# A change to a kernel

A Trainium2 kernel in raw Bass. Each change is traced through the code before it is run; then its result is given, and at the end why.

## The inputs

From the reference program:

~~~python
kernel_name = 'mk_seq_preln_d1_jaxref_r4_d73c2d'
_drawn_inputs = setup_inputs
def setup_inputs(seed: int=0):
    np.random.seed(seed)
    _w = jnp.asarray
    def _L0_attn_setup():
        import jax, jax.numpy as jnp
        import numpy as np
        D_MODEL = 256
        NUM_HEADS = 16
        B, S = (1, 1024)
        key = jax.random.key(seed)
        kx, kq, kk, kv, ko = jax.random.split(key, 5)
        std = (1.0 / D_MODEL) ** 0.5
        def trunc(k):
            return std * jax.random.truncated_normal(k, -3.0, 3.0, (D_MODEL, D_MODEL), dtype=jnp.float32)
        return {'x': jax.random.normal(kx, (B, S, D_MODEL), dtype=jnp.float32), 'W_Q': trunc(kq), 'W_K': trunc(kk), 'W_V': trunc(kv), 'W_O': trunc(ko)}
    _L0_attn_in = _L0_attn_setup()
    def _L0_ffn_setup():
        import jax, jax.numpy as jnp
        import numpy as np
        HIDDEN = 256
        MOE_FF = 128
        SHARED_FF = 704
        NUM_EXPERTS = 16
        TOP_K = 2
        NORM_TOPK = True
        key = jax.random.key(seed)
        ks = jax.random.split(key, 8)
        s = 0.02
        return {'layer_input': jax.random.normal(ks[0], (1, 512, HIDDEN), dtype=jnp.float32), 'gate_w': jax.random.normal(ks[1], (NUM_EXPERTS, HIDDEN), dtype=jnp.float32) * s, 'w_gate_up': jax.random.normal(ks[2], (NUM_EXPERTS, HIDDEN, 2 * MOE_FF), dtype=jnp.float32) * s, 'w_down': jax.random.normal(ks[3], (NUM_EXPERTS, MOE_FF, HIDDEN), dtype=jnp.float32) * s, 'shared_w_gate': jax.random.normal(ks[4], (SHARED_FF, HIDDEN), dtype=jnp.float32) * s, 'shared_w_up': jax.random.normal(ks[5], (SHARED_FF, HIDDEN), dtype=jnp.float32) * s, 'shared_w_down': jax.random.normal(ks[6], (HIDDEN, SHARED_FF), dtype=jnp.float32) * s, 'shared_gate_w': jax.random.normal(ks[7], (1, HIDDEN), dtype=jnp.float32) * s}
    _L0_ffn_in = _L0_ffn_setup()
    _d = {'L0_attn_x': _L0_attn_in['x'], 'L0_attn_W_Q': _L0_attn_in['W_Q'], 'L0_attn_W_K': _L0_attn_in['W_K'], 'L0_attn_W_V': _L0_attn_in['W_V'], 'L0_attn_W_O': _L0_attn_in['W_O'], 'L0_ffn_gate_w': _L0_ffn_in['gate_w'], 'L0_ffn_w_gate_up': _L0_ffn_in['w_gate_up'], 'L0_ffn_w_down': _L0_ffn_in['w_down'], 'L0_ffn_shared_w_gate': _L0_ffn_in['shared_w_gate'], 'L0_ffn_shared_w_up': _L0_ffn_in['shared_w_up'], 'L0_ffn_shared_w_down': _L0_ffn_in['shared_w_down'], 'L0_ffn_shared_gate_w': _L0_ffn_in['shared_gate_w']}
    _x0 = _d['L0_attn_x']
    _d['L0_attn_x'] = jax.random.normal(jax.random.fold_in(jax.random.key(seed), 1), (8, 512, 256), dtype=_x0.dtype)
    del _x0
    return _d
def setup_inputs(seed=0):
    import zlib
    import numpy as np
    out = dict(_drawn_inputs(seed))
    spreads = {}
    factors = {'L0_ffn_gate_w': 7.261,
     'L0_ffn_w_gate_up': 6.734,
     'L0_ffn_w_down': 6.73,
     'L0_ffn_shared_w_gate': 4.117,
     'L0_ffn_shared_w_up': 4.06,
     'L0_ffn_shared_w_down': 4.078,
     'L0_ffn_shared_gate_w': 8.0}
    for name, (base, spread) in spreads.items():
        noise = np.random.default_rng([zlib.crc32(name.encode()), seed]).standard_normal(out[name].shape)
        drawn = base * np.exp(spread * noise) if base else spread * noise
        out[name] = jnp.asarray(drawn.astype(out[name].dtype))
    for name, factor in factors.items():
        out[name] = (out[name] * factor).astype(out[name].dtype)
    return out
~~~

## The kernel

This version passes the check below. Parts that the changes do not touch are left out, as marked.

~~~python
import concourse.bass as bass
from concourse import mybir
from contextlib import ExitStack
P = 128
B, S, D = 8, 512, 256
H, DH = 16, 16
DK = D // P
TB = S // P
NT = B * TB
HU = 8
GH = 4
UNITS = H // HU
GROUPS = HU // GH
STRIP = P // GH
E = 16
# ... lines 16 to 51 left out
def steps_of(kind):
    before = kind in ("full", "eighth", "last")
    this = kind in ("first", "full", "eighth")
    after = kind in ("first", "full")
# ... lines 56 to 70 left out
    steps += only(before, ("x2T", 0), ("x2T", 1), ("L", 0), ("L", 1))
# ... lines 72 to 75 left out
class Work:
    def __init__(self, it, kind):
        self.steps, self.kind = steps_of(kind), kind
# ... lines 79 to 81 left out
    def amount(steps, what):
# ... lines 83 to 86 left out
        if what == "chain":
# ... lines 88 to 91 left out
    def base(self, what):
        if self.kind == "start":
            return 0
        base = self.amount(steps_of("start"), what)
        if self.kind == "first":
            return base
        full, eighth = (self.amount(steps_of(k), what) for k in ("full", "eighth"))
        base += self.amount(steps_of("first"), what)
        if self.kind == "last":
            return base + (B - 2) * full + eighth
        return (self.it - 1) * full + base
    def before(self, what, kind, which):
        return self.base(what) + self.amount(self.steps[:self.steps.index((kind, which))], what)
    def upto(self, what, kind, which):
        return self.base(what) + self.amount(self.steps[:self.steps.index((kind, which)) + 1], what)
# ... lines 107 to 111 left out
    def needed(self, kind, which):
# ... lines 113 to 115 left out
        return [] if self.kind == "start" else [(e, self.base(e)) for e in ("act", "dve")]
assert Work.amount(steps_of("full"), "ready") % WORK_BANKS == 0
def is_number(value, *which):
    return isinstance(value, int) and value in which
class Chain:
    def __init__(self, engine, sem, base=0):
        self.engine, self.sem, self.base, self.n = engine, sem, base, 0
    def step(self, instruction):
        instruction.then_inc(self.sem, 1)
        self.n += 1
    def wait(self):
        self.engine.wait_ge(self.sem, self.base + self.n)
class Ticks(Chain):
# ... lines 129 to 131 left out
    def start(self, base):
        self.base, self.n = base, 0
    def tick(self):
        self.wait()
        self.step(self.tiny())
def exact_product(pe, out, stationary, moving, start, stop):
    (s_hi, s_lo), (m_hi, m_lo) = stationary, moving
# ... lines 139 to 145 stand in the diff
        return ctx.enter_context(nc.sbuf_tensor(name, shape, dt))
    def ps(name, shape):
        return ctx.enter_context(nc.psum_tensor(name, shape, f32))
    def sem(name):
        return ctx.enter_context(nc.semaphore(name))
    wstage = sb("wstage", [P, 4, DK, D], f32)
# ... lines 152 to 158 stand in the diff
    zeros = sb("zeros", [P, 4, D], f32)
    xb = sb("xb", [P, TB, D], f32)
    xn = sb("xn", [P, TB, D], f32)
    xT_hi = sb("xT_hi", [P, DK, S], f32r)
    xT_lo = sb("xT_lo", [P, DK, S], f32r)
    qk_sb = sb("qk_sb", [P, 2, 2, S], f32r)
    q_st = [sb(f"q_st{u}", [P, HU, S], f32r) for u in range(UNITS)]
    k_st = [sb(f"k_st{u}", [P, HU, S], f32r) for u in range(UNITS)]
# ... lines 167 to 169 left out
    max_row = [sb(f"max_row{u}", [HU, S], f32r) for u in range(UNITS)]
    o_raw = sb("o_raw", [P, 2, S], f32)
    inverse = sb("inverse", [P, TB, GH], f32)
    o_tok = sb("o_tok", [P, TB, D], f32)
    oT_hi, oT_lo = sb("oT_hi", [P, DK, S], f32r), sb("oT_lo", [P, DK, S], f32r)
    xres = sb("xres", [P, TB, D], f32)
    x1 = sb("x1", [P, TB, D], f32)
    xn2 = sb("xn2", [P, TB, D], f32)
    x2T = sb("x2T", [P, DK, S], f32)
# ... lines 179 to 183 left out
    ps_o = ps("ps_o", [P, S])
    ps_w = ps("ps_w", [P, WORK_BANKS, BANK])
    weights_in, gates_in = sem("weights_in"), sem("gates_in")
    stack_made = [sem(f"stack_made{u}") for u in range(UNITS)]
    zeros_made, weights_split = sem("zeros_made"), sem("weights_split")
# ... lines 189 to 201 left out
    dve_chain, pool_chain, dve_ticks, pool_ticks = (sem(n) for n in ("dve_chain", "pool_chain", "dve_ticks", "pool_ticks"))
    x_v = x.rearrange("b (t p) d -> b p t d", p=P)
    x1_v = x1_dram.rearrange("(b t p) d -> b p t d", b=B, p=P)
    xn2_v = xn2_dram.rearrange("(b t p) d -> b p t d", b=B, p=P)
# ... lines 206 to 210 left out
    def iterations(engine, body):
        body(0, "first")
        with engine.Fori(1, B - 1) as it:
            body(it, "full")
        body(B - 1, "eighth")
        body(B, "last")
    def has(kind):
        return kind in ("full", "eighth", "last"), kind != "last", kind in ("first", "full")
# ... lines 219 to 221 left out
    block = ctx.enter_context(nc.Block())
    @block.sync
    def _(sp):
        sp.dma_start(xb[:, :, :], batch(x_v, 0)).then_inc(x_in, 16)
        for n, w in enumerate((wq, wk, wv, wo)):
            sp.dma_start(wstage[:, n], w).then_inc(weights_in, 16)
        sp.dma_start(gates_sb[:, :, :], gates).then_inc(gates_in, 16)
        def stack_out_of_sbuf(w, u):
            sp.wait_ge(freed["dve"], w.freed("K", u)[1])
            for op in range(2):
                sp.dma_start(qk_dram[u, op], qk_sb[:, op].bitcast(f32)).then_inc(stack_out, 16)
# ... lines 233 to 246 left out
        def body(it, kind):
            w = Work(it, kind)
            before, this, after = has(kind)
# ... lines 250 to 259 left out
            if kind == "first":
                sp.wait_ge(zeros_made, 1)
                for n in range(MOE_TILES // 4):
                    sp.dma_start(xg_dram[n * 4:(n + 1) * 4].rearrange("t p d -> p t d"), zeros[:, :, :]).then_inc(zero_rows_out, 16)
            if before:
# ... lines 265 to 267 left out
                sp.dma_start(batch(xn2_v, it - 1), xn2[:, :, :]).then_inc(xn2_out, 16)
# ... lines 269 to 277 left out
        sp.wait_ge(x1_out, 16 * (B + 1))
        sp.wait_ge(xn2_out, 16 * (B + 1))
        sp.wait_ge(zero_rows_out, 16 * (MOE_TILES // 4))
    @block.gpsimd
    def _(pool):
# ... lines 283 to 291 left out
        first.wait()
        for m in (ident, ident16):
            first.step(pool.affine_select(out=m[:, :], in_=m[:, :], compare_op=ALU.not_equal, fill=1.0, base=0,
                                          pattern=[[-1, P]], channel_multiplier=1))
        first.step(pool.affine_select(out=mask16[:, :], in_=mask16[:, :], compare_op=ALU.is_ge, fill=NEG, base=0,
                                      pattern=[[-1, P]], channel_multiplier=1))
# ... lines 298 to 302 left out
        def layer_norm(n, source, target, base):
            chain = Chain(pool, pool_chain, base)
            mv = mean_var[n]
            chain.step(pool.tensor_scalar(out=rstd[n][:, :], in0=mv[:, :, 1], scalar1=EPS, scalar2=None, op0=ALU.add))
            chain.wait()
            chain.step(pool.tensor_tensor(out=rstd[n][:, :], in0=rstd[n][:, :], in1=minus_half[:, :], op=ALU.pow))
            chain.wait()
# ... lines 310 to 314 left out
        def masks(q, g):
            for p in range(PAIRS):
# ... lines 317 to 319 left out
                for first_col, step, number in [[(0, BANK, 2)], [(0, BANK, 2), (3 * P, BANK, 2)], [(0, 2 * P, 4)]][(p >= 2) + (p >= 4)]:
                    diagonal = v.rearrange("p (k n) -> p k n", n=step)[:, :, first_col:first_col + P]
                    last = pool.affine_select(out=diagonal, in_=diagonal, compare_op=ALU.is_ge, fill=0.0, base=0,
                                              pattern=[[0, number], [1, P]], channel_multiplier=-1)
                last.then_inc(mask_done, 1)
        LN_STEPS = 2
# ... lines 326 to 333 left out
        def body(it, kind):
            w = Work(it, kind)
            base = tiny + LN_STEPS if kind == "first" else tiny + 2 * LN_STEPS + (it - 1) * 2 * LN_STEPS
# ... lines 337 to 339 left out
            if kind == "last":
                base = base - LN_STEPS
                ticks.base -= LN_TICKS
            before, this, after = has(kind)
            if before:
                for g in range(GROUPS):
                    masks(2 * it - 1, g)
            if after:
                pool.wait_ge(work_ready, w.base("ready"))
                norm_x(it + 1, base)
                base = base + LN_STEPS
            if this:
                masks(2 * it, 0)
            if before:
                pool.wait_ge(moments_done[1], it)
                pool.wait_ge(xn2_out, 16 * it)
                pool.wait_ge(work_ready, w.base("ready"))
                ticks.tick()
                _, last = layer_norm(1, x1, xn2, base)
# ... lines 359 to 363 left out
    def _(act):
        def step(w, it, kind, which):
            if kind in EMPTIED_BY and kind not in ("max", "oT", "O", "L"):
                act.wait_ge(work_ready, w.upto("ready", kind, which))
                bank = ps_w[:, w.bank(kind, which), :]
            if kind == "xT":
                act.activation(xT_hi[:, which, :], bank, ACT.Copy).then_inc(hi_done, 1)
            elif kind == "Q":
                q = (it + 1) * UNITS if which == 0 and w.kind != "start" else it * UNITS + which
                if not is_number(q, 0):
                    act.wait_ge(stack_out, 32 * q)
                act.activation(qk_sb[:, 0, 0, :], bank, ACT.Copy, scale=SCALE).then_inc(hi_done, 1)
            elif kind == "K":
                act.activation(qk_sb[:, 1, 0, :], bank, ACT.Copy).then_inc(hi_done, 1)
            elif kind == "oTT":
                act.activation(oT_hi[:, which, :], bank, ACT.Copy).then_inc(hi_done, 1)
            elif kind == "mT":
                if w.kind != "first":
                    act.wait_ge(max_row_in[which], 16 * it)
                act.activation(max_row[which][:, :], bank[0:HU, :], ACT.Copy).then_inc(freed["act"], 1)
            elif kind == "V":
                act.activation(v_aug[:, 2 * which:2 * which + 2, :, 0:DH], bank.rearrange("p (t h d) -> p t h d", t=2, h=H), ACT.Copy)\
                   .then_inc(freed["act"], 1)
            elif kind == "x2T":
                act.activation(x2T[:, which, :], bank, ACT.Copy).then_inc(freed["act"], 1)
            elif kind == "S":
                u, g, p = which
                G = GROUPS * (2 * it - u) + g
                if p == 0 and not is_number(G, 0, 1):
                    act.wait_ge(pv_done, G - 1)
                act.wait_ge(scores_ready, PAIRS * G + p + 1)
                act.activation(probs[:, g, p * PAIR:(p + 1) * PAIR], ps_s[:, (PAIRS * g + p) % 2, :], ACT.Exp).then_inc(exp_done, 1)
            elif kind == "PV":
                G = group_of(it, which)
                act.wait_ge(pv_done, G + 1)
                if w.kind != "first":
                    act.wait_ge(work_ready, w.base("ready") if which in (1, 2) else w.upto("ready", "oT", {3: 1, 0: 2}[which]))
                act.activation(o_raw[:, which % 2, :], ps_o[:, :], ACT.Copy).then_inc(o_copied, 1)
        def body(it, kind):
            w = Work(it, kind)
            for name, which in w.steps:
                step(w, it, name, which)
        body(0, "start")
# ... lines 407 to 419 stand in the diff
            for t in range(TB):
                chain.step(dve.bn_stats(out=stats[n][:, t, :], in_=source[:, t, :]))
            chain.wait()
# ... lines 423 to 426 left out
            return chain.n
        def lower(w, kind, which, hi_part, lo_part, scale=1.0):
            dve.wait_ge(hi_done, w.upto("hi", kind, which))
            dve.scalar_tensor_tensor(out=lo_part, in0=ps_w[:, w.bank(kind, which), :], scalar=scale,
                                     in1=hi_part.bitcast(f32), op0=ALU.mult, op1=ALU.subtract).then_inc(freed["dve"], 1)
        def step(w, it, kind, which):
# ... lines 433 to 447 left out
                dve.tensor_reduce(out=neg_max[u][:, qt, h:h + len(heads)],
                                  in_=bank[:, 0:len(heads) * width].rearrange("p (h n) -> p h n", h=len(heads)),
                                  axis=AX.X, op=ALU.max, negate=True).then_inc(freed["dve"], 1)
# ... lines 451 to 457 stand in the diff
                dve.tensor_tensor(out=o_tok[:, :, head * DH:(head + GH) * DH].rearrange("p t (h d) -> p t h d", h=GH), in0=v[:, :, :, 0:DH],
                                  in1=inverse[:, :, :].unsqueeze(3).to_broadcast([P, TB, GH, DH]), op=ALU.mult).then_inc(freed["dve"], 1)
            elif kind == "O":
                if which == 0:
                    dve.wait_ge(xres_in, 16 * it)
                    dve.wait_ge(x1_out, 16 * it)
                    dve.wait_ge(xn2_out, 16 * it)
                dve.tensor_tensor(out=x1[:, 2 * which:2 * which + 2, :], in0=bank.rearrange("p (t d) -> p t d", t=2),
# ... lines 466 to 472 stand in the diff
                else:
                    dve.wait_ge(x_in, 16 if w.kind == "start" else 16 * (it + 2))
                    moments(0, xb, base)
            elif kind == "L":
                dve.tensor_copy(logits_all[:, bass.ds((it - 1) * TB + 2 * which, 2), :],
                                bank[:, 0:2 * LOGITS].rearrange("p (t e) -> p t e", t=2)).then_inc(freed["dve"], 1)
        def body(it, kind):
            w = Work(it, kind)
            for name, which in w.steps:
# ... lines 482 to 487 stand in the diff
            step(start, 0, name, which)
        dve.memset(k_st[1][ROW_M:P].bitcast(f32), 1.0).then_inc(stack_made[1], 1)
        iterations(dve, body)
    @block.tensor
    def _(pe):
# ... lines 493 to 496 left out
        def transposed(w, kind, k, source):
            out = bank_for(w, kind, k)
            for t in range(TB):
                last = pe.transpose(out[:, t * P:(t + 1) * P], source[:, t, k * P:(k + 1) * P], ident[:, :])
            last.then_inc(work_ready, 1)
        def project_qk(w, kind, u):
            out, n, cols = bank_for(w, kind, u), ("Q", "K").index(kind), slice(u * P, (u + 1) * P)
            for k in range(DK):
                last = exact_product(pe, out, (w_hi[:, n, k, cols], w_lo[:, n, k, cols]), (xT_hi[:, k, :], xT_lo[:, k, :]),
                                     start=k == 0, stop=k == DK - 1)
            last.then_inc(work_ready, 1)
        def project_tokens(w, kind, which, parts, n):
            out = bank_for(w, kind, which)
            for t in (2 * which, 2 * which + 1):
                for k in range(DK):
                    last = exact_product(pe, out[:, (t % 2) * D:(t % 2 + 1) * D], tuple(v[:, k, t * P:(t + 1) * P] for v in parts),
                                         (w_hi[:, n, k, :], w_lo[:, n, k, :]), start=k == 0, stop=k == DK - 1)
# ... lines 514 to 527 left out
        def score_pair(it, q, u, g, p):
# ... lines 529 to 531 left out
            if not is_number(n, 0, 1):
                pe.wait_ge(exp_done, n - 1)
            for hh in range(GH):
                for kt in range(TB):
                    pair, col, width = block_of(hh, kt)
                    if pair == p:
                        h = g * GH + hh
                        last = pe.matmul(ps_s[:, (PAIRS * g + p) % 2, col:col + width], k_st[u][0:ROWS_ALL, h, kt * P:(kt + 1) * P],
                                         q_st[u][0:ROWS_ALL, h, kt * P:S], start=True, stop=True)
            last.then_inc(scores_ready, 1)
        def p_v(q, u, g):
            G = GROUPS * q + g
            pe.wait_ge(mask_done, PAIRS * (G + 1))
            if not is_number(G, 0):
                pe.wait_ge(o_copied, G)
            for kt in range(TB):
                for hh in range(GH):
                    pair, col, width = block_of(hh, kt)
                    last = pe.matmul(ps_o[hh * STRIP:(hh + 1) * STRIP, kt * P:S], v_aug[:, kt, u * HU + g * GH + hh, :],
                                     probs[:, g, pair * PAIR + col:pair * PAIR + col + width], start=kt == 0, stop=kt == TB - 1)
            last.then_inc(pv_done, 1)
        def max_rows(w, u):
            out = bank_for(w, "mT", u)
            pe.wait_ge(freed["dve"], w.freed("max", (u, GROUPS - 1, len(MAX_JOBS) - 1))[1])
            for t in range(TB):
                last = pe.transpose(out[0:HU, t * P:(t + 1) * P], neg_max[u][:, t, :], ident[:, :])
            last.then_inc(work_ready, 1)
        def step(w, it, kind, which):
            if kind == "xT":
                if which == 0:
                    pe.wait_ge(xn_done, 1 if w.kind == "start" else it + 2)
                transposed(w, kind, which, xn)
# ... lines 564 to 567 left out
            elif kind == "S":
# ... lines 569 to 581 left out
            elif kind == "oT":
# ... lines 583 to 585 left out
                for t in range(TB):
                    last = pe.transpose(out[:, t * P:(t + 1) * P], o_raw[:, which % 2, t * P:(t + 1) * P], ident[:, :])
# ... lines 588 to 609 left out
        def body(it, kind):
            w = Work(it, kind)
            for name, which in w.steps:
                step(w, it, name, which)
        pe.wait_ge(pool_chain, POOL_CONSTS)
        pe.wait_ge(weights_split, 1)
# ... lines 616 to 619 left out
FT = (FF + P - 1) // P
FF_LAST = FF - (FT - 1) * P
F = 128
EW = DK * 2 * F + D
MOE_TILES = (2 * B * S + E * (P - 1)) // P
MOE_TILES += -MOE_TILES % 4
TILE_PAIRS = MOE_TILES // 2
# ... lines 627 to 633 stand in the diff
        return ctx.enter_context(nc.sbuf_tensor(name, shape, dt))
    def sem(name):
        return ctx.enter_context(nc.semaphore(name))
    iota_e, iota_t = sb("iota_e", [P, E]), sb("iota_t", [P, MOE_TILES])
    before, ones = sb("before", [P, P], bf16), sb("ones", [P, P], bf16)
# ... lines 639 to 641 left out
    hot = sb("hot", [P, 2, NT, E])
    both = sb("both", [P, NT, E], bf16)
    counts, incl, excl = sb("counts", [P, E, NT]), sb("incl", [P, E, NT]), sb("excl", [P, E, NT])
    one_col = sb("one_col", [P, E * NT])
    total, tiles_i, tiles = sb("total", [P, E]), sb("tiles_i", [P, E], i32), sb("tiles", [P, E])
    tiles_to, tiles_before, base = sb("tiles_to", [P, E]), sb("tiles_before", [P, E]), sb("base", [P, E])
    slot_of, slot_f = sb("slot_of", [P, NT, E]), sb("slot_f", [P, 2, NT])
    passed, expert_f = sb("passed", [P, MOE_TILES, E]), sb("expert_f", [P, MOE_TILES])
    ps_rank = ctx.enter_context(nc.psum_tensor("ps_rank", [P, NT, E], f32))
    ps_count = ctx.enter_context(nc.psum_tensor("ps_count", [P, NT, E], f32))
# ... lines 652 to 658 stand in the diff
        width = FF if src is shared_up else EW
        for first in range(0, src.shape[1], width):
            cols = slice(first, first + width)
            chunks.append((src[:, cols], hi[:, cols], lo[:, cols]))
# ... lines 663 to 672 stand in the diff
        pool.iota(iota_t[:, :], pattern=[[1, MOE_TILES]], base=0, channel_multiplier=0, allow_small_or_imprecise_dtypes=True).then_inc(consts_done, 1)
        pool.memset(one_col[:, :], 1.0).then_inc(consts_done, 1)
        pool.memset(ones[:, :], 1.0).then_inc(consts_done, 1)
        pool.memset(before[:, :], 1.0).then_inc(consts_raw, 1)
        pool.wait_ge(consts_raw, 1)
        pool.affine_select(out=before[:, :], in_=before[:, :], compare_op=ALU.is_gt, fill=0.0, base=0,
                           pattern=[[1, P]], channel_multiplier=-1).then_inc(consts_done, 1)
        for n, (_, hi, lo) in enumerate(chunks):
            pool.wait_ge(hi_done, n + 1)
            pool.tensor_tensor(out=lo, in0=stage[:, n % 2, 0:hi.shape[1]], in1=hi.bitcast(f32), op=ALU.subtract).then_inc(lo_done, 1)
    @block.scalar
    def _(act):
        for n, (_, hi, _) in enumerate(chunks):
# ... lines 686 to 689 left out
            act.activation(hi, stage[:, n % 2, 0:hi.shape[1]], ACT.Copy).then_inc(hi_done, 1)
    @block.tensor
    def _(pe):
# ... lines 693 to 695 left out
        pe.matmul(ps_rank[:, :, :].rearrange("p t e -> p (t e)"), before[:, :], flat, start=True, stop=True)
        pe.matmul(ps_count[:, :, :].rearrange("p t e -> p (t e)"), ones[:, :], flat, start=True, stop=True).then_inc(counts_ready, 1)
    @block.vector
    def _(dve):
        chain = Chain(dve, dve_steps)
        def do(instruction):
            chain.step(instruction)
            chain.wait()
        for t in range(NT):
            chain.step(dve.max(out=top[:, t, :], in_=logits_all[:, t, 0:E]))
        chain.wait()
        dve.tensor_tensor(out=args[:, 0, :], in0=top[:, :, 1], in1=top[:, :, 0], op=ALU.subtract).then_inc(args_ready, 1)
        dve.tensor_scalar(out=args[:, 1, :], in0=logits_all[:, :, E], scalar1=-1.0, scalar2=None, op0=ALU.mult).then_inc(args_ready, 1)
        for t in range(NT):
            chain.step(dve.max_index(out=index[:, t, :], in_max=top[:, t, :], in_values=logits_all[:, t, 0:E]))
        chain.wait()
        do(dve.tensor_copy(index_f[:, :, :], index[:, :, 0:2]))
        dve.wait_ge(consts_done, 5)
        for c in range(2):
            chain.step(dve.tensor_tensor(out=hot[:, c], in0=iota_e[:, :].unsqueeze(1).to_broadcast([P, NT, E]),
                                         in1=index_f[:, :, c].unsqueeze(2).to_broadcast([P, NT, E]), op=ALU.is_equal))
        chain.wait()
# ... lines 718 to 721 left out
        dve.tensor_copy(weight[:, 0, :], args[:, 0, :])
        dve.tensor_tensor(out=weight[:, 1, :], in0=exps[:, 0, :], in1=args[:, 0, :], op=ALU.mult)
        dve.tensor_copy(gate[:, :], args[:, 1, :])
# ... lines 725 to 728 left out
        do(dve.tensor_tensor(out=excl[:, :, :], in0=incl[:, :, :], in1=counts[:, :, :], op=ALU.subtract))
# ... lines 730 to 733 left out
        do(dve.tensor_tensor_scan(tiles_to[:, :], one_col[:, 0:E], tiles[:, :], 0.0, ALU.mult, ALU.add))
        do(dve.tensor_tensor(out=tiles_before[:, :], in0=tiles_to[:, :], in1=tiles[:, :], op=ALU.subtract))
        do(dve.scalar_tensor_tensor(out=base[:, :], in0=tiles_before[:, :], scalar=float(P), in1=excl[:, :, 0], op0=ALU.mult, op1=ALU.subtract))
        do(dve.tensor_tensor(out=excl[:, :, :], in0=excl[:, :, :], in1=base[:, :].unsqueeze(2).to_broadcast([P, E, NT]), op=ALU.add))
# ... lines 738 to 741 left out
        dve.tensor_copy(slots[:, :, :], slot_f[:, :, :])
        do(dve.tensor_tensor(out=passed[:, :, :], in0=iota_t[:, :].unsqueeze(2).to_broadcast([P, MOE_TILES, E]),
                             in1=tiles_to[:, :].unsqueeze(1).to_broadcast([P, MOE_TILES, E]), op=ALU.is_ge))
# ... lines 745 to 751 stand in the diff
        return ctx.enter_context(nc.sbuf_tensor(name, shape, dt))
    def sem(name):
# ... lines 754 to 761 stand in the diff
    h_hi, h_lo = sb("h_hi", [P, FT, S], f32r), sb("h_lo", [P, FT, S], f32r)
    xg, y_e = (v.rearrange("p (two t) d -> p two t d", two=2) for v in (xn[:, :, :], x1[:, :, :]))
    xgT_hi, xgT_lo = xT_hi, xT_lo
    hT_hi, hT_lo = (v[:, 0:2, 0:2 * P] for v in (h_hi, h_lo))
    silu_e, h_e = (v[:, :, 0:2 * F].rearrange("p two (t f) -> p two t f", t=2) for v in (silu, h))
    srow = sb("srow", [P, 2, TB, D])
# ... lines 768 to 774 stand in the diff
    up_ready, silu_done, h_done, h_hi_done, h_split = (sem(n) for n in ("up_ready", "silu_done", "h_done", "h_hi_done", "h_split"))
    down_ready, y_done = sem("down_ready"), sem("y_done")
    rows_in, scattered = [sem("rows_in0"), sem("rows_in1")], [sem("scattered0"), sem("scattered1")]
    moe_in, moe_out = [sem("moe_in0"), sem("moe_in1")], [sem("moe_out0"), sem("moe_out1")]
    m_xT, m_xT_hi, m_xT_split = sem("m_xT"), sem("m_xT_hi"), sem("m_xT_split")
    m_up, m_silu, m_h = sem("m_up"), sem("m_silu"), sem("m_h")
    m_hT, m_hT_hi, m_hT_split = sem("m_hT"), sem("m_hT_hi"), sem("m_hT_split")
# ... lines 782 to 785 left out
    x1_v, xn2_v, y1_v = rows(x1_dram), rows(xn2_dram), rows(y1_dram)
    out_v = out.rearrange("b (t p) d -> b p t d", p=P)
    xg_pairs, yg_pairs = (v.rearrange("(q t) p d -> q p t d", t=2) for v in (xg_dram, yg_dram))
    SCATTERS = 2 * TB * 16
    def item(view, n):
        return view[n] if isinstance(n, int) else view[bass.ds(n, 1)].squeeze(0)
    PER = E // HALF
# ... lines 793 to 811 left out
    block = ctx.enter_context(nc.Block())
    @block.sync
    def _(sp):
        def load_xn(b):
            sp.dma_start(xn[:, :, :], item(xn2_v, b)).then_inc(xn_in, 16)
        def load_x1(b):
            sp.wait_ge(x1_left, 16 * b)
            sp.dma_start(x1[:, :, :], item(x1_v, b)).then_inc(x1_in, 16)
        def load_next_xn(b, more):
            if more:
                sp.wait_ge(xT_ready, DK * (b + 1))
                load_xn(b + 1)
# ... lines 824 to 832 stand in the diff
                    sp.wait_ge(w_split, e - 1)
                sp.dma_start(stage[:, i % 2, :], item(experts, e)).then_inc(stage_in[i % 2], 16)
            sp.wait_ge(y_done, TB * (b + 1))
            sp.dma_start(item(y1_v, b), x1[:, :, :]).then_inc(x1_left, 16)
        def load_pair(q, par):
            if not is_number(q, 0, 1):
                sp.wait_ge(m_xT, q - 1)
            sp.dma_start(xg[:, par], item(xg_pairs, q)).then_inc(moe_in[par], 16)
        def two_pairs(q, more):
            if more:
                load_pair(q + 2, 0)
                load_pair(q + 3, 1)
        def tiles():
            for par in range(2):
                sp.wait_ge(scattered[par], SCATTERS * HALF)
# ... lines 848 to 850 left out
            load_xn(HALF)
# ... lines 852 to 854 left out
        def load_y1(b):
            sp.dma_start(y1[:, :, :], item(y1_v, b)).then_inc(y1_in, 16)
        def second_half(b, more):
            load_x1(b)
            load_next_xn(b, more)
            sp.wait_ge(both_added, 2 * TB * (b - HALF) + TB)
            sp.dma_start(item(out_v, b - HALF), y1[:, :, :]).then_inc(result_out, 16)
            if more:
                sp.wait_ge(result_out, 16 * (b - HALF + 1))
# ... lines 864 to 884 stand in the diff
        for par in range(2):
            pool.wait_ge(scattered[par], SCATTERS * HALF)
            pool.wait_ge(moe_out[par], 8 * TILE_PAIRS)
        for m in range(NT):
# ... lines 889 to 892 left out
            for c in range(2):
                pool.indirect_dma_start(out=back[:, m % TB, c, :], out_offset=None, in_=yg_rows,
                                        in_offset=bass.IndirectOffsetOnAxis(ap=slots[:, c, n:n + 1], axis=0)).then_inc(gathered[m % TB], 16)
    @block.scalar
    def _(act):
# ... lines 898 to 901 left out
        def shared(b, more, beside=None):
# ... lines 903 to 915 left out
            if more:
                split_xT(b + 1)
        def first_half(b, more):
            def split_expert(i):
                e = b * PER + i
                act.wait_ge(stage_in[i % 2], 8 * (e - i % 2) + 16)
                act.activation(expert(e, 0, 0, EW), stage[:, i % 2, :], ACT.Copy).then_inc(w_hi_done, 1)
            shared(b, more, split_expert)
# ... lines 924 to 926 left out
        def two_pairs(q, more):
            for par in range(2):
                act.wait_ge(m_up, q + par + 1)
                if not is_number(q, 0):
                    act.wait_ge(m_h, q + par - 1)
                act.activation(silu_e[:, par], ps[:, UP_BANK + par, :].rearrange("p (t f) -> p t f", t=2)[:, :, 0:F], ACT.Silu)\
                   .then_inc(m_silu, 1)
            for par in range(2):
                if more:
# ... lines 936 to 938 left out
            for par in range(2):
                act.wait_ge(m_down, q + par + 1)
                if not is_number(q, 0):
# ... lines 942 to 944 left out
                act.dma_start(item(yg_pairs, q + par), y_e[:, par]).then_inc(moe_out[par], 16)
# ... lines 946 to 952 left out
    def _(dve):
        def split_xT(b):
            for k in range(DK):
                dve.wait_ge(xT_hi_done, b * DK + (k + 1))
                dve.tensor_tensor(out=xT_lo[:, k, :], in0=ps[:, k, :], in1=xT_hi[:, k, :].bitcast(f32), op=ALU.subtract).then_inc(xT_split, 1)
        def shared(b, more, beside):
            for j in range(FT + 1):
# ... lines 960 to 966 left out
                if j > 0:
                    dve.wait_ge(h_hi_done, n)
                    dve.tensor_tensor(out=h_lo[0:width(j - 1), j - 1, :], in0=h[0:width(j - 1), (j - 1) % 2, :],
                                      in1=h_hi[0:width(j - 1), j - 1, :].bitcast(f32), op=ALU.subtract).then_inc(h_split, 1)
                if 1 <= j <= PER:
                    beside(j - 1)
            if more:
                split_xT(b + 1)
            dve.wait_ge(x1_in, 16 * (b + 1))
            for t in range(TB):
                dve.wait_ge(down_ready, b * 2 + (t // 2 + 1))
                dve.scalar_tensor_tensor(out=x1[:, t, :], in0=ps[:, 6 + t // 2, (t % 2) * D:(t % 2 + 1) * D],
                                         scalar=gate[:, bass.ds(b * TB + t, 1)], in1=x1[:, t, :], op0=ALU.mult, op1=ALU.add).then_inc(y_done, 1)
        def add_rows(c, t, n, buffer, done):
            dve.scalar_tensor_tensor(out=buffer[:, t, :], in0=back[:, t, c, :], scalar=weight[:, c, bass.ds(n, 1)],
# ... lines 982 to 988 left out
        def first_half(b, more):
            def split_expert(i):
                e = b * PER + i
                dve.wait_ge(w_hi_done, e + 1)
                dve.tensor_tensor(out=expert(e, 1, 0, EW), in0=stage[:, i % 2, :], in1=expert(e, 0, 0, EW).bitcast(f32),
                                  op=ALU.subtract).then_inc(w_split, 1)
            shared(b, more, split_expert)
        def split_x(q, par):
            dve.wait_ge(m_xT_hi, q + 1)
            dve.tensor_tensor(out=xgT_lo[:, par, :], in0=ps[:, X_BANK + par, :], in1=xgT_hi[:, par, :].bitcast(f32), op=ALU.subtract)\
               .then_inc(m_xT_split, 1)
        def two_pairs(q, more):
            for par in range(2):
                dve.wait_ge(m_silu, q + par + 1)
                if not is_number(q, 0):
                    dve.wait_ge(m_hT, q + par - 1)
                dve.tensor_tensor(out=h_e[:, par], in0=ps[:, UP_BANK + par, :].rearrange("p (t f) -> p t f", t=2)[:, :, F:2 * F],
                                  in1=silu_e[:, par], op=ALU.mult).then_inc(m_h, 1)
            for par in range(2):
                if more:
                    split_x(q + 2 + par, par)
                dve.wait_ge(m_hT_hi, q + par + 1)
                dve.tensor_tensor(out=hT_lo[:, par, :], in0=ps[:, H_BANK + par, 0:2 * P], in1=hT_hi[:, par, :].bitcast(f32),
                                  op=ALU.subtract).then_inc(m_hT_split, 1)
# ... lines 1013 to 1016 left out
        def second_half(b, more):
# ... lines 1018 to 1023 left out
            shared(b, more, add_old)
# ... lines 1025 to 1028 left out
            for t in range(TB):
                add_second(m + t, t, b * TB + t, x1)
        two_halves(dve, split_xT, first_half, tiles, second_half)
# ... lines 1032 to 1038 stand in the diff
                    last = pe.transpose(ps[:, k, t * P:(t + 1) * P], xn[:, t, k * P:(k + 1) * P], ident[:, :])
                last.then_inc(xT_ready, 1)
        def shared(b, more):
# ... lines 1042 to 1051 left out
            if more:
                transpose_xn(b + 1)
            pe.wait_ge(y_done, b * TB)
            for j in range(FT):
                pe.wait_ge(h_split, b * FT + j + 1)
                for t in range(TB):
                    last = exact_product(pe, ps[:, 6 + t // 2, (t % 2) * D:(t % 2 + 1) * D],
                                         tuple(v[0:width(j), j, t * P:(t + 1) * P] for v in (h_hi, h_lo)),
                                         tuple(v[0:width(j), j * D:(j + 1) * D] for v in (down_hi, down_lo)),
                                         start=j == 0 and t % 2 == 0, stop=j == FT - 1 and t % 2 == 1)
                    if j == FT - 1 and t % 2:
                        last.then_inc(down_ready, 1)
        def experts_of(q):
# ... lines 1065 to 1080 stand in the diff
                                     tuple(v[:, par, n * P:(n + 1) * P] for v in (xgT_hi, xgT_lo)),
                                     tuple(expert(chosen[t], part, k * 2 * F, (k + 1) * 2 * F) for part in range(2)),
                                     start=k == 0, stop=k == DK - 1)
# ... lines 1084 to 1091 stand in the diff
        def project_down(q, par, chosen):
            pe.wait_ge(m_hT_split, q + 1)
            if not is_number(q, 0, 1):
                pe.wait_ge(m_y, q - 1)
            for t in range(2):
                last = exact_product(pe, ps[:, Y_BANK + par, t * D:(t + 1) * D], tuple(v[:, par, t * P:(t + 1) * P] for v in (hT_hi, hT_lo)),
# ... lines 1098 to 1126 stand in the diff
    dram = lambda name, shape: nc.dram_tensor(name, shape, f32).ap()
    x1_dram, xn2_dram, y1_dram = (dram(n, [B * S, D]) for n in ("x1_dram", "xn2_dram", "y1_dram"))
    qk_dram = dram("qk_dram", [UNITS, 2, P, 2, S])
    xg_dram, yg_dram = (dram(n, [MOE_TILES, P, D]) for n in ("xg_dram", "yg_dram"))
    with ExitStack() as whole:
        sb = lambda name, shape, dt: whole.enter_context(nc.sbuf_tensor(name, shape, dt))
# ... lines 1133 to 1148 stand in the diff
    import concourse.bacc as bacc
    from concourse.bass_utils import run_bass_kernel_spmd
    def by_input(w):
        w = np.asarray(w)
        return np.ascontiguousarray(w.T.reshape(-1, P, w.shape[0]).transpose(1, 0, 2))
    gates = by_input(np.concatenate([np.asarray(L0_ffn_gate_w), np.asarray(L0_ffn_shared_gate_w)]))
# ... lines 1155 to 1157 left out
    shared_up = by_input(np.concatenate(tiles)).reshape(P, -1)
    down = np.zeros((FT * P, D), np.float32)
    down[:FF] = np.asarray(L0_ffn_shared_w_down).T
    shared_down = np.ascontiguousarray(down.reshape(FT, P, D).transpose(1, 0, 2)).reshape(P, -1)
    gate_up = np.asarray(L0_ffn_w_gate_up).reshape(E, DK, P, 2 * F).transpose(0, 2, 1, 3).reshape(E, P, -1)
    experts = np.ascontiguousarray(np.concatenate([gate_up, np.asarray(L0_ffn_w_down)], axis=2))
    arrays = {"x": np.asarray(L0_attn_x), "wq": by_input(L0_attn_W_Q), "wk": by_input(L0_attn_W_K), "wv": by_input(L0_attn_W_V),
              "wo": by_input(L0_attn_W_O), "gates": gates, "shared_up": shared_up, "shared_down": shared_down, "experts": experts}
    nc = bacc.Bacc("TRN2", target_bir_lowering=False, num_devices=1)
    args = [nc.dram_tensor(n, a.shape, mybir.dt.from_np(a.dtype), kind="ExternalInput").ap() for n, a in arrays.items()]
    out = nc.dram_tensor("out", (B, S, D), mybir.dt.float32, kind="ExternalOutput").ap()
# ... lines 1169 to 1171 left out
~~~

## The check

Each version is built for the chip and then run in the instruction-level simulator with its race detector on. The run must end, and the outputs must be finite and agree with the reference within bounds. A version can fail by a data race, a semaphore race, a deadlock, NaN or inf, wrong values, a read of memory that it has not written, or a refusal by the build. The simulator fills memory that was never written with NaN and refuses most reads of bytes that still belong to an earlier tile. The race detector takes semaphore waits and drains, with what follows from them, as order. Queue order serves between TensorE's matmuls and transposes, except in the row-tile case below; on another engine it does not order a compute instruction's write after an earlier compute instruction's read, whatever the distance. It also counts as data races, when nothing orders them, two engines on one PSUM bank and 32-partition quadrant, reads included; two matmuls from different row tiles of one tiling mode into one bank and quadrant; and two Pool instructions in which different Q7 cores both read or both write the same 16 partitions, the cores being counted from each operand's start partition. A wait on an engine's compute instruction covers its earlier compute instructions. Most reads of SBUF or PSUM bytes last written under another tensor's name are refused, padding included.

## Change 1, to the kernel above

~~~diff
--- before.py
+++ after.py
@@ -139,7 +139,7 @@
     pe.matmul(out, s_hi, m_hi, start=start, stop=False)
     pe.matmul(out, s_hi, m_lo, start=False, stop=False)
     return pe.matmul(out, s_lo, m_hi, start=False, stop=stop)
-def build_attention(nc, ctx, x, wq, wk, wv, wo, gates, logits_all, qk_dram, x1_dram, xn2_dram, xg_dram):
+def build_attention(nc, ctx, ident, x, wq, wk, wv, wo, gates, logits_all, qk_dram, x1_dram, xn2_dram, xg_dram):
     f32, f32r, bf16 = mybir.dt.float32, mybir.dt.float32r, mybir.dt.bfloat16
     ALU, ACT, AX = mybir.AluOpType, mybir.ActivationFunctionType, mybir.AxisListType
     def sb(name, shape, dt):
@@ -152,7 +152,6 @@
     w_hi = sb("w_hi", [P, 4, DK, D], f32r)
     w_lo = sb("w_lo", [P, 4, DK, D], f32r)
     gates_sb = sb("gates_sb", [P, DK, LOGITS], f32)
-    ident = sb("ident", [P, P], f32)
     ident16 = sb("ident16", [P, P], bf16)
     mask16 = sb("mask16", [P, P], bf16)
     minus_half = sb("minus_half", [P, TB], f32)
@@ -407,13 +406,7 @@
         iterations(act, body)
     @block.vector
     def _(dve):
-        at_start = Chain(dve, dve_chain)
-        dve.wait_ge(weights_in, 64)
-        at_start.step(dve.tensor_copy(w_hi[:, :, :, :], wstage[:, :, :, :]))
-        at_start.wait()
-        dve.tensor_tensor(out=w_lo[:, :, :, :], in0=wstage[:, :, :, :], in1=w_hi[:, :, :, :].bitcast(f32), op=ALU.subtract)\
-           .then_inc(weights_split, 1)
-        at_start = at_start.n
+        PARTS_STEPS = 1
         ticks = Ticks(dve, dve_ticks, lambda: dve.memset(dve_scratch[:, :], 0.0))
         def moments(n, source, base):
             chain = Chain(dve, dve_chain, base)
@@ -451,7 +444,7 @@
             elif kind == "oT":
                 dve.wait_ge(freed["dve"], w.before("dve", kind, which))
                 v = bank.rearrange("p (t h c) -> p t h c", t=TB, h=GH)
-                chain = Chain(dve, dve_chain, w.before("chain", kind, which) + at_start)
+                chain = Chain(dve, dve_chain, w.before("chain", kind, which) + PARTS_STEPS)
                 chain.step(dve.reciprocal(inverse[:, :, :], v[:, :, :, DH]))
                 chain.wait()
                 head = {0: 0, 1: GH, 2: HU, 3: HU + GH}[which]
@@ -466,7 +459,7 @@
                                   in1=xres[:, 2 * which:2 * which + 2, :], op=ALU.add).then_inc(freed["dve"], 1)
             elif kind in ("moments_x", "moments_x1"):
                 ticks.start(w.before("ticks", kind, which))
-                base = w.before("chain", kind, which) + at_start
+                base = w.before("chain", kind, which) + (0 if w.kind == "start" else PARTS_STEPS)
                 if kind == "moments_x1":
                     dve.wait_ge(freed["dve"], w.freed("O", 1)[1])
                     moments(1, x1, base)
@@ -482,6 +475,12 @@
                 step(w, it, name, which)
         start = Work(0, "start")
         step(start, 0, "moments_x", 0)
+        dve.wait_ge(weights_in, 64)
+        parts = Chain(dve, dve_chain, TB)
+        parts.step(dve.tensor_copy(w_hi[:, :, :, :], wstage[:, :, :, :]))
+        parts.wait()
+        dve.tensor_tensor(out=w_lo[:, :, :, :], in0=wstage[:, :, :, :], in1=w_hi[:, :, :, :].bitcast(f32), op=ALU.subtract)\
+           .then_inc(weights_split, 1)
         dve.memset(k_st[0][0:ROW_M].bitcast(f32), 0.0).then_inc(stack_made[0], 1)
         dve.memset(k_st[0][ROW_M:P].bitcast(f32), 1.0).then_inc(stack_made[0], 1)
         for name, which in start.steps[1:]:
@@ -627,7 +626,7 @@
 X_BANK, UP_BANK, H_BANK, Y_BANK = 0, 2, 4, 6
 SLOTS = MOE_TILES * P
 HALF = B // 2
-def build_routing(nc, ctx, logits_all, slots, tile_expert, weight, gate, shared_up, shared_down, stage, up_parts, down_parts):
+def build_routing(nc, ctx, logits_all, slots, tile_expert, weight, gate, xn2_dram, xn, shared_up, shared_down, stage, up_parts, down_parts):
     f32, bf16, i32, u32 = mybir.dt.float32, mybir.dt.bfloat16, mybir.dt.int32, mybir.dt.uint32
     ALU, ACT, AX = mybir.AluOpType, mybir.ActivationFunctionType, mybir.AxisListType
     def sb(name, shape, dt=f32):
@@ -652,7 +651,7 @@
     consts_done, consts_raw = sem("consts_done"), sem("consts_raw")
     args_ready, exps_ready = sem("args_ready"), sem("exps_ready")
     choices_ready, counts_ready = sem("choices_ready"), sem("counts_ready")
-    dve_steps = sem("dve_steps")
+    dve_steps, first_in = sem("dve_steps"), sem("first_in")
     stage_in, hi_done, lo_done = [sem("w_stage_in0"), sem("w_stage_in1")], sem("w_hi_made"), sem("w_lo_made")
     chunks = []
     for src, (hi, lo) in ((shared_up, up_parts), (shared_down, down_parts)):
@@ -663,10 +662,12 @@
     block = ctx.enter_context(nc.Block())
     @block.sync
     def _(sp):
+        sp.dma_start(xn[:, :, :], xn2_dram[0:S].rearrange("(t p) d -> p t d", p=P)).then_inc(first_in, 16)
         for n, (src, _, _) in enumerate(chunks):
             if n >= 2:
                 sp.wait_ge(lo_done, n - 1)
             sp.dma_start(stage[:, n % 2, 0:src.shape[1]], src).then_inc(stage_in[n % 2], 16)
+        sp.wait_ge(first_in, 16)
     @block.gpsimd
     def _(pool):
         pool.iota(iota_e[:, :], pattern=[[1, E]], base=0, channel_multiplier=0, allow_small_or_imprecise_dtypes=True).then_inc(consts_done, 1)
@@ -745,7 +746,7 @@
         do(dve.tensor_reduce(out=expert_f[:, :], in_=passed[:, :, :], axis=AX.X, op=ALU.add))
         dve.tensor_scalar(out=tile_expert[:, :], in0=expert_f[:, :], scalar1=float(E - 1), scalar2=None, op0=ALU.min)
 def build_ffn(nc, ctx, slots, tile_expert, weight, gate, x1_dram, xn2_dram, xg_dram, yg_dram, y1_dram,
-              stage, up_parts, down_parts, experts, out):
+              ident, xn, stage, up_parts, down_parts, experts, out):
     f32, f32r = mybir.dt.float32, mybir.dt.float32r
     ALU, ACT = mybir.AluOpType, mybir.ActivationFunctionType
     def sb(name, shape, dt=f32):
@@ -754,8 +755,6 @@
         return ctx.enter_context(nc.semaphore(name))
     (up_hi, up_lo), (down_hi, down_lo) = up_parts, down_parts
     ex = sb("ex", [P, E, 2, EW], f32r)
-    ident = sb("ident_f", [P, P])
-    xn = sb("xn_f", [P, TB, D])
     x1 = sb("x1_f", [P, TB, D])
     xT_hi, xT_lo = sb("xT_hi_f", [P, DK, S], f32r), sb("xT_lo_f", [P, DK, S], f32r)
     silu, h = sb("silu", [P, 2, S]), sb("h", [P, 2, S])
@@ -768,7 +767,6 @@
     back = srow[:, :, :, :].rearrange("p a (t c) d -> p (a t) c d", c=2)
     y1 = sb("y1", [P, TB, D])
     ps = ctx.enter_context(nc.psum_tensor("ps_f", [P, 8, BANK], f32))
-    ident_made = sem("ident_made")
     stage_in, w_hi_done, w_split = [sem("stage_in0"), sem("stage_in1")], sem("w_hi_done"), sem("w_split")
     xn_in, x1_in, x1_left = sem("xn_in"), sem("x1_in_f"), sem("x1_left")
     xT_ready, xT_hi_done, xT_split = sem("xT_ready"), sem("xT_hi_done"), sem("xT_split")
@@ -824,9 +822,6 @@
         def first_half(b, more):
             load_x1(b)
             load_next_xn(b, more)
-            for par in range(2):
-                sp.wait_ge(scattered[par], SCATTERS * b)
-                sp.dma_start(srow[:, par], item(xn2_v, b * 2 + par)).then_inc(rows_in[par], 16)
             for i in range(PER):
                 e = b * PER + i
                 if not is_number(e, 0, 1):
@@ -864,21 +859,21 @@
                 load_y1(b - HALF + 1)
             sp.wait_ge(both_added, 2 * TB * (b - HALF + 1))
             sp.dma_start(item(out_v, b), x1[:, :, :]).then_inc(x1_left, 16)
-        load_xn(0)
         two_halves(sp, lambda b: None, first_half, tiles, second_half)
         sp.wait_ge(result_out, 16 * HALF)
         sp.wait_ge(x1_left, 16 * B)
     @block.gpsimd
     def _(pool):
-        pool.memset(ident[:, :], 0.0).then_inc(ident_made, 1)
-        pool.wait_ge(ident_made, 1)
-        pool.affine_select(out=ident[:, :], in_=ident[:, :], compare_op=ALU.not_equal, fill=1.0, base=0,
-                           pattern=[[-1, P]], channel_multiplier=1).then_inc(ident_made, 1)
         xg_rows, yg_rows = (v.rearrange("n p d -> (n p) d") for v in (xg_dram, yg_dram))
+        for b in range(2):
+            pool.dma_start(srow[:, b], xn2_v[b]).then_inc(rows_in[b], 16)
         for n in range(NT):
             b, t = divmod(n, TB)
             if t == 0:
                 pool.wait_ge(rows_in[b % 2], 16 * (b // 2 + 1))
+            if t == 2 and 1 <= b < B - 1:
+                pool.wait_ge(scattered[(b - 1) % 2], SCATTERS * ((b - 1) // 2 + 1))
+                pool.dma_start(srow[:, (b - 1) % 2], xn2_v[b + 1]).then_inc(rows_in[(b - 1) % 2], 16)
             for c in range(2):
                 pool.indirect_dma_start(out=xg_rows, out_offset=bass.IndirectOffsetOnAxis(ap=slots[:, c, n:n + 1], axis=0),
                                         in_=srow[:, b % 2, t, :], in_offset=None).then_inc(scattered[b % 2], 16)
@@ -1032,7 +1027,8 @@
     @block.tensor
     def _(pe):
         def transpose_xn(b):
-            pe.wait_ge(xn_in, 16 * (b + 1))
+            if not is_number(b, 0):
+                pe.wait_ge(xn_in, 16 * b)
             pe.wait_ge(xT_split, b * DK)
             for k in range(DK):
                 for t in range(TB):
@@ -1065,16 +1061,12 @@
             return [pe.value_load(tile_expert[0:1, bass.ds(q * 2 + t, 1)], min_val=0, max_val=E - 1) for t in range(2)]
         def transpose_x(q, par):
             pe.wait_ge(moe_in[par], 8 * (q - par) + 16)
-            if not is_number(q, 0, 1):
-                pe.wait_ge(m_xT_split, q - 1)
             for n in range(2 * DK):
                 t, k = divmod(n, DK)
                 last = pe.transpose(ps[:, X_BANK + par, n * P:(n + 1) * P], xg[:, par, t, k * P:(k + 1) * P], ident[:, :])
             last.then_inc(m_xT, 1)
         def gate_and_up(q, par, chosen):
             pe.wait_ge(m_xT_split, q + 1)
-            if not is_number(q, 0, 1):
-                pe.wait_ge(m_h, q - 1)
             for n in range(2 * DK):
                 t, k = divmod(n, DK)
                 last = exact_product(pe, ps[:, UP_BANK + par, t * 2 * F:(t + 1) * 2 * F],
@@ -1084,8 +1076,6 @@
             last.then_inc(m_up, 1)
         def transpose_h(q, par):
             pe.wait_ge(m_h, q + 1)
-            if not is_number(q, 0, 1):
-                pe.wait_ge(m_hT_split, q - 1)
             for t in range(2):
                 last = pe.transpose(ps[:, H_BANK + par, t * P:(t + 1) * P], h_e[:, par, t, :], ident[:, :])
             last.then_inc(m_hT, 1)
@@ -1098,29 +1088,30 @@
                                      tuple(expert(chosen[t], part, DK * 2 * F, EW) for part in range(2)), start=True, stop=True)
             last.then_inc(m_down, 1)
         def two_pairs(q, more):
+            if more:
+                transpose_x(q + 2, 0)
             chosen = []
             for par in range(2):
                 chosen.append(experts_of(q + par))
                 gate_and_up(q + par, par, chosen[par])
-            for par in range(2):
-                if more:
-                    transpose_x(q + 2 + par, par)
-                transpose_h(q + par, par)
+            transpose_h(q, 0)
+            if more:
+                transpose_x(q + 3, 1)
+            transpose_h(q + 1, 1)
             for par in range(2):
                 project_down(q + par, par, chosen[par])
         def tiles():
-            pe.wait_ge(w_split, E)
             pe.wait_ge(xT_split, HALF * DK)
+            for par in range(2):
+                transpose_x(par, par)
             pe.wait_ge(h_done, HALF * FT)
             pe.wait_ge(y_done, HALF * TB)
-            for par in range(2):
-                transpose_x(par, par)
+            pe.wait_ge(w_split, E)
             pairs_loop(pe, two_pairs)
             pe.wait_ge(m_xT_split, TILE_PAIRS)
             pe.wait_ge(m_h, TILE_PAIRS)
             pe.wait_ge(m_hT_split, TILE_PAIRS)
             pe.wait_ge(m_y, TILE_PAIRS)
-        pe.wait_ge(ident_made, 2)
         two_halves(pe, transpose_xn, shared, tiles, shared)
 def block_program(nc, x, wq, wk, wv, wo, gates, shared_up, shared_down, experts, out):
     f32, i32 = mybir.dt.float32, mybir.dt.int32
@@ -1133,16 +1124,18 @@
         logits_all = sb("logits_all", [P, NT, LOGITS], f32)
         slots, tile_expert = sb("slots", [P, 2, NT], i32), sb("tile_expert", [P, MOE_TILES], i32)
         weight, gate = sb("weight", [P, 2, NT], f32), sb("gate", [P, NT], f32)
+        ident = sb("ident", [P, P], f32)
         with ExitStack() as ctx:
-            build_attention(nc, ctx, x, wq, wk, wv, wo, gates, logits_all, qk_dram, x1_dram, xn2_dram, xg_dram)
+            build_attention(nc, ctx, ident, x, wq, wk, wv, wo, gates, logits_all, qk_dram, x1_dram, xn2_dram, xg_dram)
+        xn = sb("xn_f", [P, TB, D], f32)
         stage = sb("stage", [P, 2, EW], f32)
         up_parts, down_parts = ([sb(f"{n}_{part}", [P, width], mybir.dt.float32r) for part in ("hi", "lo")]
                                 for n, width in (("up", DK * 2 * FF), ("down", FT * D)))
         with ExitStack() as ctx:
-            build_routing(nc, ctx, logits_all, slots, tile_expert, weight, gate, shared_up, shared_down, stage, up_parts, down_parts)
+            build_routing(nc, ctx, logits_all, slots, tile_expert, weight, gate, xn2_dram, xn, shared_up, shared_down, stage, up_parts, down_parts)
         with ExitStack() as ctx:
             build_ffn(nc, ctx, slots, tile_expert, weight, gate, x1_dram, xn2_dram, xg_dram, yg_dram, y1_dram,
-                      stage, up_parts, down_parts, experts, out)
+                      ident, xn, stage, up_parts, down_parts, experts, out)
 def kernel(L0_attn_x, L0_attn_W_Q, L0_attn_W_K, L0_attn_W_V, L0_attn_W_O, L0_ffn_gate_w, L0_ffn_w_gate_up, L0_ffn_w_down,
            L0_ffn_shared_w_gate, L0_ffn_shared_w_up, L0_ffn_shared_w_down, L0_ffn_shared_gate_w):
     import numpy as np
~~~

### Trace

1. The hunks in order.
 - `build_attention` takes `ident`; its local `ident` goes.
 - Vector start: the `w_hi`/`w_lo` split moves after `moments_x`, with `parts` based at `TB`. Later bases add `PARTS_STEPS` = 1, the start's `moments_x` adds 0.
 - Routing: SP loads batch 0 of `xn2_dram` into `xn`, with new semaphore `first_in`.
 - FFN: `ident_f`, `xn_f`, `ident_made`, `load_xn(0)` and Pool's identity build go. `srow` loads move from SP to Pool.
 - `transpose_xn` waits 16 lower and not at all for b = 0.
 - PE pair functions lose waits on `m_xT_split`, `m_h` and `m_hT_split` (PSUM banks 0 to 5). `two_pairs` and `tiles` are reordered.
 - `block_program` allocates `ident` outermost and `xn_f` before `stage`.

2. Does `dve_chain` still count? `moments` steps `bn_stats` `TB` = 4 times, so it reaches 4 (lines 423 to 426 are left out; no further chain step is printed). `parts.step` makes 5 and `parts.wait()` asks for 4 + 1. The first `oT` base is the preceding amounts plus 1. `w_lo` ends with `.then_inc(weights_split, 1)`, and that wait on the tensor queue covers both parts. `moments_x` needs only `x_in`, whose DMA is first on SP, so no cycle forms.

3. Who writes `ident` before the FFN reads it? Attention's Pool does, through `affine_select` over `(ident, ident16)`, under the same tensor. The PE there waits on `POOL_CONSTS`. The tensor outlives attention, so its bytes are not handed on. `logits_all` crosses blocks in the same way.

4. `xn_f` is 4*256*4 = 4096 B, and was already in the FFN total; routing's tensors are small (`stage` 6144 B, up parts 22528, down parts 12288, `passed` 5120), so space is not a question. Batch 0 is loaded in routing after attention's `sp.wait_ge(xn2_out, ...)`, and `sp.wait_ge(first_in, 16)` ends the queue that issued it. The FFN reads the same name.

5. Does `xn_in` agree with the loads? Batches 1, 2, 3 come through `load_next_xn`, and 4 through `load_xn(HALF)`. `transpose_xn(1)` waits 16, `transpose_xn(4)` waits 64 (four loads), `transpose_xn(7)` waits 112 (seven). Batch 1 overwrites `xn` only after `sp.wait_ge(xT_ready, DK * (b + 1))` = 2, so both transposes have read it.

6. Pool's `srow` loads. Slots 0 and 1 get batches 0 and 1. At b = 1, t = 2: wait `scattered[0]` >= 128, then batch 2 goes into slot 0. At b = 2: `scattered[1]` >= 128, batch 3 into slot 1. At b = 6: `scattered[1]` >= 128*3, batch 7. `SCATTERS` is 2*4*16 = 128, exactly one batch. Reads at b = 2 wait `rows_in[0]` >= 32, at b = 7 `rows_in[1]` >= 64; each slot's next load is issued only after its previous one was consumed. The overwrites and the semaphore values both hold.

7. The new order in PE's `tiles`: `transpose_x(0, 0)` and `transpose_x(1, 1)` write banks 0 and 1 after `xT_split` >= 8 and before the `h_done`, `y_done` and `w_split` waits of `tiles`. The DVE subtraction that increments `xT_split` reads banks 0 and 1 and itself follows ACT's `xT_hi_done`. So the shared transposes have been consumed. The `xgT_hi` write over `xT_hi` comes after `m_xT`, a PE increment that follows all PE matmuls of batch 3. `h_done` and `y_done` still precede the first use of the later banks.

8. Removed `m_h` wait in `gate_and_up(q, par)`: UP bank must be free of pair q-2, that is `m_h` >= q-1. For q = 2 the preceding trip's `transpose_h(1, 1)` waited `m_h` >= 2. DVE's `h_e` itself follows ACT through `m_silu`. The order is carried by that wait.

9. Removed `m_hT_split` wait in `transpose_h(q, par)`: for q = 2, `project_down(0, 0)` had waited `m_hT_split` >= 1, and for pair 3 `project_down(1, 1)` had waited >= 2. H banks are safe.

10. Removed `m_xT_split` wait in `transpose_x`. It guarded bank `X_BANK + par`, which ACT copies to `xgT_hi` and DVE reads in `split_x`. The second call, `transpose_x(q + 3, 1)`, stands after `gate_and_up(q + 1, 1, ...)`, which waits `m_xT_split` >= q + 2. Bank 1 is therefore free.

11. The first call, `transpose_x(q + 2, 0)`, now stands before both `gate_and_up` calls. Middle trip, q = 4: it rewrites bank 0, last holding pair 4. The previous trip ended with `project_down(3, 1)`, waiting `m_hT_split` >= 4. DVE's trip for q = 2 issues `split_x(4, 0)`, `hT_lo` of 2, `split_x(5, 1)`, `hT_lo` of 3. The fourth increment comes after `split_x(4, 0)`, and a wait on an engine's compute instruction covers its earlier compute instructions. So in middle trips, and likewise at the last one with `more`, bank 0 is free.

12. First trip, q = 0: is there any such wait before `transpose_x(2, 0)`? No trip precedes it. The PE queue reads `transpose_x(0, 0)`, `transpose_x(1, 1)`, `h_done` >= 4*6, `y_done` >= 16, `w_split` >= 16, then `transpose_x(2, 0)`. The last three waits are met by DVE work of the first halves, which come before the tiles in `two_halves`. None covers `split_x(0, 0)`, which needs `m_xT_hi` >= 1 from ACT.

13. Could `moe_in[0]` >= 8*2 + 16 = 32 give the order? Its second load is `load_pair(2, 0)`, which waits `m_xT` >= 2 - 1 = 1 and nothing else. `m_xT` is the PE's own transpose of pair 0, not its readers. SP's `two_pairs` holds only those loads. `pairs_loop` and the openings of SP's, ACT's and DVE's `tiles` are left out, but no printed wait on the PE side connects ACT's copy or DVE's subtraction of pair 0 with the rewrite.

14. Consequence: the PE transposes pair 2 into bank 0, all partitions, unordered with ACT's and DVE's reads of pair 0 in that bank. The Trainium skill's PSUM page says the hardware does not arbitrate two engines on one bank and quadrant, so semaphores must. The wait that did it was `pe.wait_ge(m_xT_split, q - 1)`, here >= 1. `gate_and_up(0, 0)` waits for that very value, but later in the queue.

15. Would it be another class first? A late read would also take wrong rows, but the detector flags the unordered pair whatever the timing, since it goes by waits. Nothing deadlocks: every increment still has its producer, and the load that `transpose_x(2, 0)` waits for needs only `m_xT` >= 1, from `transpose_x(0, 0)` earlier in the PE queue. Everything before the tiles closes. The forecast is a data race on PSUM bank 0 between PE's `transpose_x(2, 0)` and the readers of pair 0 in the first trip. The remaining doubt lies in the unseen `pairs_loop`.

Verdict before the run: it fails with a data race (chance of passing: 10 in 100).

### Result

The version failed with a data race.

~~~text
PsumBankConflict: PSUM bank conflict (core 0): PE WRITE(ps_f) and the earlier Activation READ(ps_f) both use PSUM bank 0, partitions 0-31, and nothing orders them: the earlier instruction is Activation instruction #384 and engine PE is only synchronized with Activation instructions through #383.
Prior Instruction I-4529 : ACT Activation wait:S[m_xT]>=1 out=[dt.float32r@xT_hi_f_set:[[1024, 128], [1, 512]]] in=[dt.float32@ps_f_set:[[4096, 128], [1, 512]], 0, 1, 0] func=ActivationFunctionType.Copy  update:S[m_xT_hi]++1
Current Instruction I-6057 :  PE Matmult wait:S[moe_in0]>=32 out=[dt.float32@ps_f_set:[[4096, 128], [1, 128]]] in=[dt.float32@ident_set:[[128, 128], [1, 128]], dt.float32@xn_f_set:[[1024, 128], [1, 128]]] start_tensor_calc=True stop_tensor_calc=True is_transpose=True tile_size=(128, 128) tile_position=(0, 0) 
~~~

## Trying a fix

Steps 12 to 14 found this fault. In the message, PE I-6057, with moe_in0 >= 32, is `transpose_x(2, 0)` and writes PSUM bank 0. Activation I-4529, with m_xT >= 1, is the copy of pair 0; PE is synchronized only through #383, one instruction short of #384. The removed `m_xT_split` guard covered it.

~~~diff
--- before.py
+++ after.py
@@ -1062,4 +1062,6 @@
         def transpose_x(q, par):
             pe.wait_ge(moe_in[par], 8 * (q - par) + 16)
+            if not is_number(q, 0, 1):
+                pe.wait_ge(m_xT_split, q - 1)
             for n in range(2 * DK):
                 t, k = divmod(n, DK)
~~~

Pair 2 now waits for `m_xT_split` >= 1. That increment follows DVE's read of bank 0 and, through `m_xT_hi`, ACT's. The wait needs only pair 0, already transposed, so no cycle forms. `xgT_hi` stays safe under the earlier transpose, since ACT first waits for both `m_up` counts. The removed `m_h` and `m_hT_split` waits are covered by `transpose_h` and `project_down`. The doubt lies in second-half code that the first run did not reach. Chance of passing: 88 in 100.

The patched version passed the check.

The pass confirms that this wait orders the first trip; no chip ran the patched version. It cures the fault and adds new order only there: elsewhere the wait repeats what `gate_and_up(q + 1, 1)` or `project_down` already gave. It takes back one kind of the removed waits, so whether that wait is redundant after the first trip was not tested. The forecast's point on `xgT_hi` guessed that ACT's next copy stands in left-out lines after the `m_up` waits.

## Why change 1 failed

The rule that decides the case is that of the check and of the PSUM page: accesses of two engines to one bank and quadrant must be ordered, reads included, by semaphore waits or drains or by what follows from them. Before the change `transpose_x(2, 0)` stood behind `gate_and_up(0, 0)` and also carried its own wait for `m_xT_split` >= 1. The change took away both protections at once; either would have sufficed in the first trip.

A chip could be harmed if the two accesses overlap in time: the PSUM page says two engines on one bank and quadrant are not arbitrated, raise `PSUM_COLLISION`, and colliding reads mostly return wrong data. Without overlap in time, a late copy would take pair 2's rows (not run).

The trace in hindsight. The trace's forecast was right, by the real cause. Steps 12 and 13 decided it, and they hold: no wait of PE before `transpose_x(2, 0)` covers pair 0's readers, and the `moe_in[0]` wait gives no such order. The recount agrees on 80 tiles (5120 B for `passed`), 128 per scattered batch, 64 and 112 for `xn_in`, and `m_hT_split` >= 4 before the q = 4 trip.

Step 2 rested on left-out lines for there being no chain step beyond the four printed; steps 13 and 15 left `pairs_loop` open. The failing run settles the latter for this pair: nothing unseen ordered it. Step 14 also named DVE's read. The message names only ACT, but DVE's subtraction waits for that same ACT copy through `m_xT_hi`, so a PE ordered after the subtraction would be ordered after the copy too; DVE's read was therefore unordered as well. The patched version supports the closures of steps 2 to 9 in the simulator only; since it has the `m_xT_split` wait again, it does not test those of steps 10 and 11, which rest on the printed waits.

To carry over. When a PE write into a reused PSUM bank is moved ahead of other work and its wait is deleted as redundant, trace the first trip: the wait that covers later trips may come from an earlier trip that does not yet exist.
